# A change to a kernel

A Trainium2 kernel in Tile for eight cores. Each change is traced through the code before it is run; then its result is given, and at the end why.

## The inputs

From the reference program:

~~~python
kernel_name = 'mk_xattn_ffn_d1_seqx_r8_701e8e'
~~~

The reference program's inputs, by name, type and shape, before any split over the cores:

~~~text
x: bfloat16 [4, 256, 256]
ctx_2048: bfloat16 [4, 256, 256]
mask_BxS2_ff1: bfloat16 [4, 256]
L0_xattn_Wq: bfloat16 [256, 256]
L0_xattn_bq: bfloat16 [256]
L0_xattn_Wk: bfloat16 [256, 256]
L0_xattn_bk: bfloat16 [256]
L0_xattn_Wv: bfloat16 [256, 256]
L0_xattn_bv: bfloat16 [256]
L0_xattn_Wqf: bfloat16 [64, 16]
L0_xattn_Wkf: bfloat16 [64, 16]
L0_xattn_Wo: bfloat16 [256, 256]
L0_xattn_bo: bfloat16 [256]
L0_ffn_gate_w: bfloat16 [256, 8]
L0_ffn_w1: bfloat16 [8, 256, 1024]
L0_ffn_b1: bfloat16 [8, 1024]
L0_ffn_w2: bfloat16 [8, 1024, 256]
L0_ffn_b2: bfloat16 [8, 256]
L0_ffn_wd: bfloat16 [8, 256, 32]
L0_ffn_wu: bfloat16 [8, 32, 256]
L0_ffn_sw1: bfloat16 [256, 1024]
L0_ffn_sb1: bfloat16 [1024]
L0_ffn_sw2: bfloat16 [1024, 256]
L0_ffn_sb2: bfloat16 [256]
L0_ffn_swd: bfloat16 [256, 32]
L0_ffn_swu: bfloat16 [32, 256]
~~~

## The kernel

This version passes the check below.

~~~python
import numpy as np
import ml_dtypes
from concourse import mybir
from concourse.masks import make_identity
F32 = mybir.dt.float32
BF = mybir.dt.bfloat16
ALU = mybir.AluOpType
ACT = mybir.ActivationFunctionType
ALL = ("core_a", "core_b", "hbm")
PAIR = ("core_a", "core_b")
GROUPS = [list(range(8))]
CAP = 160
NS = 2 * CAP
NA = 128
NB = NS - NA
def input_shard_spec():
    spec = {
        "x": (PAIR, "hbm", None),
        "ctx_2048": (PAIR, None, None),
        "mask_BxS2_ff1": (PAIR, None),
    }
    for n in ("w1", "w2", "wd", "wu"):
        spec["L0_ffn_" + n] = (ALL, None, None)
    for n in ("b1", "b2"):
        spec["L0_ffn_" + n] = (ALL, None)
    return spec
def _const_b():
    p = np.arange(128)
    center = np.concatenate([np.eye(256) - 1.0 / 256, np.zeros((256, 1)), np.full((256, 1), 1.0 / 256)], axis=1)
    tri = (p[:, None] <= p[None, :]).astype(np.float64)
    pos = np.arange(CAP) + 1
    slot = np.concatenate([pos[:128], -pos[:128], pos[128:], -pos[128:]])
    iota = np.broadcast_to(slot[None, :], (128, NS))
    ipart = np.stack([slot[0:128], slot[128:256], np.tile(slot[256:320], 2)], axis=1)
    eps = np.zeros((128, 8, 17))
    hi = float(np.float32(1e-8).astype(ml_dtypes.bfloat16))
    eps[0, :, 16] = hi
    eps[1, :, 16] = 1e-8 - hi
    vcol = np.zeros((128, 1))
    root = float(np.sqrt(256 * 1e-5))
    vcol[0] = float(np.float32(root).astype(ml_dtypes.bfloat16))
    vcol[1] = root - vcol[0]
    return np.concatenate([center[0:128], center[128:256], tri, iota, eps.reshape(128, 136), ipart, vcol], axis=1).astype(ml_dtypes.bfloat16)
def kernel(tc, ins, outs):
    nc = tc.nc
    W = {k.replace("L0_xattn_", "").replace("L0_ffn_", ""): v for k, v in ins.items()}
    cb_d = nc.inline_tensor(_const_b(), name="cst_b")
    with tc.sbuf_pool(name="sb", bufs=1) as sb, tc.psum_pool(name="psp", bufs=8) as pp:
        def T(shape, dt, name):
            return sb.tile(shape, dt, name=name)
        comm = dict(
            every=T([128, 8, 256], BF, "every"),
            oh=T([128, 8, 2], BF, "oh"),
            slots=nc.dram_tensor("slot_rows", [8, 128], BF),
            yA=T([128, 8, 256], BF, "yAall"),
            yB=T([128, 8, 256], BF, "yBall"),
            yC=T([128, 9, 256], BF, "yCall"),
            ofull=T([128, 8, 256], BF, "ofull"),
        )
        ET = mybir.EngineType
        warm = T([128, 512], BF, "warm")
        nc.vector.memset(warm[:], 0.0)
        ident = T([128, 128], BF, "ident")
        eps = T([128, 1], F32, "eps")
        nc.gpsimd.memset(eps[:], 1e-5)
        scr = T([128, 2], F32, "scr")
        nc.scalar.activation(out=scr[:, 0:1], in_=eps[:], func=ACT.Sqrt)
        with (
            tc.collective(replica_groups=GROUPS, shared_outs=[v[:] for v in comm.values()], sems=11) as cc,
            tc.manual_schedule(engines={ET.PE, ET.Activation, ET.DVE, ET.Pool, ET.SP}),
        ):
            _body(tc, nc, ins, outs[0], W, cb_d, sb, pp, T, comm, cc, warm, eps, scr, ident)
def _body(tc, nc, ins, out, W, cb_d, sb, pp, T, comm, cc, warm, eps, scr, ident):
    every, oh, slots = comm["every"], comm["oh"], comm["slots"]
    yAall, yBall, yCall, ofull = comm["yA"], comm["yB"], comm["yC"], comm["ofull"]
    PE, DVE, SC, PL = nc.tensor, nc.vector, nc.scalar, nc.gpsimd
    def ps(name, dt=F32):
        return pp.tile([128, 512 if dt == F32 else 1024], dt, tag="ps", name=name)
    def bcast(sem, dst, src, **kw):
        cc.remote_dma_broadcast_einops(dst[:], src[:], remote_sem=cc.sems[sem], **kw)
        cc.wait_inc(cc.sems[sem], 16, acquire=[dst[:]])
    AG = dict(repeat="R p f -> S p R f")
    A2A = dict(rearrange="R p S f -> S p R f")
    cb = T([128, 516 + 128 + NS + 140], BF, "cb")
    ctx = T([128, 2, 256], BF, "ctx")
    x = T([128, 256], BF, "x")
    wk = T([128, 2, 256], BF, "wk")
    wq = T([128, 2, 256], BF, "wq")
    wv = T([128, 2, 256], BF, "wv")
    wo = T([128, 2, 256], BF, "wo")
    wf = T([64, 2, 16], BF, "wf")
    bk = T([128, 2], BF, "bk")
    bq = T([128, 2], BF, "bq")
    boc = T([128, 2], BF, "boc")
    msk = T([128, 2], BF, "msk")
    gw = T([128, 2, 8], BF, "gw")
    w1 = T([128, 2, 1024], BF, "w1")
    w2 = T([128, 8, 256], BF, "w2")
    b1 = T([128, 8], BF, "b1")
    b1z = T([128, 1024], BF, "b1z")
    sw1 = T([128, 2, 1024], BF, "sw1")
    sw2 = T([128, 8, 256], BF, "sw2")
    sb1 = T([128, 8], BF, "sb1")
    bvz = T([128, 256], BF, "bvz")
    wd = T([128, 2, 128], BF, "wd")
    wu = T([128, 256], BF, "wu")
    swd = T([128, 2, 128], BF, "swd")
    swu = T([128, 256], BF, "swu")
    Z = T([128, 2, 8, 128], BF, "Z")
    def two(a):
        return a.rearrange("(t p) d -> p t d", p=128)
    def half(a, w):
        return a[128 * w:128 * w + 128].rearrange("(t p) -> p t", p=64)
    def col(a):
        return a.rearrange("(t p) -> p t", p=128)
    ones3 = T([128, 192], BF, "ones3")
    ones = ones3[:, 0:128]
    make_identity(nc, ident[:])
    DVE.memset(Z[:], 0.0)
    DVE.memset(bvz[:], 0.0)
    hd = T([128, NS], BF, "hd")
    hsd = T([128, 128], BF, "hsd")
    for t in (b1z, swd, wd, swu, wu):
        DVE.memset(t[:], 0.0)
    DVE.memset(ones3[:], 1.0)
    ebase = T([128, 8], F32, "ebase")
    DVE.memset(ebase[:], float(np.e))
    for o, i in (
        (ctx[:], two(ins["ctx_2048"][0, :, :])),
        (wk[:], two(W["Wk"][:, :])),
        (wf[:, 0, :], W["Wkf"][:, :]),
        (wf[:, 1, :], W["Wqf"][:, :]),
        (x[:], ins["x"][0, :, :]),
        (wv[:], two(W["Wv"][:, :])),
        (wq[:], two(W["Wq"][:, :])),
        (cb[:], cb_d[:, :]),
        (wo[:], two(W["Wo"][:, :])),
        (bvz[0:1, :], W["bv"][:].unsqueeze(0)),
        (sw1[:], two(W["sw1"][:, :])),
    ):
        nc.sync.dma_start(out=o, in_=i)
    for o, i in (
        (bk[:], col(W["bk"][:])),
        (msk[:], col(ins["mask_BxS2_ff1"][0, :])),
        (bq[0:64], half(W["bq"], 0)),
        (bq[64:128], half(W["bq"], 1)),
        (boc[:], col(W["bo"][:])),
        (gw[:], two(W["gate_w"][:, :])),
    ):
        PL.dma_start(out=o, in_=i)
    msk32 = T([128, 2], F32, "msk32")
    PL.tensor_copy(out=msk32[:], in_=msk[:])
    vext = T([128, 2, 16, 17], BF, "vext")
    PL.tensor_copy(out=vext[:, :, :, 16], in_=msk[:].unsqueeze(2).to_broadcast([128, 2, 16]))
    id32 = T([128, 128], F32, "id32")
    sp = T([128, 16, 8], BF, "sp")
    PL.tensor_copy(out=id32[:], in_=ident[:])
    PL.memset(sp[:], 0.0)
    for t in (hd, hsd):
        PL.memset(t[:], 0.0)
        PL.memset(t[32:33, :], 1.0)
    for o, i in (
        (b1z[0:1, :], W["b1"][0, :].unsqueeze(0)),
        (sb1[:], col(W["sb1"][:])),
        (swd[:, :, 0:32], two(W["swd"][:, :])),
        (w1[:], two(W["w1"][0, :, :])),
        (wd[:, :, 0:32], two(W["wd"][0, :, :])),
        (b1[:], col(W["b1"][0, :])),
        (w2[:], two(W["w2"][0, :, :])),
        (wu[0:32, :], W["wu"][0, :, :]),
        (wu[32:33, :], W["b2"][0, :].unsqueeze(0)),
        (sw2[:], two(W["sw2"][:, :])),
        (swu[0:32, :], W["swu"][:, :]),
        (swu[32:33, :], W["sb2"][:].unsqueeze(0)),
    ):
        nc.sync.dma_start(out=o, in_=i)
    def fill(n, cols=512):
        wm = ps("warm_ps")
        for _ in range(n):
            PE.matmul(wm[:, 0:cols], lhsT=warm[:, 0:128], rhs=warm[:, 0:cols], start=True, stop=True)
    fill(4)
    cen = [cb[:, 0:258], cb[:, 258:516]]
    tri = cb[:, 516:644]
    iota = cb[:, 644:644 + NS]
    epsr = cb[:, 644 + NS:780 + NS]
    vcol = cb[:, 783 + NS:784 + NS]
    ipart = cb[:, 780 + NS:783 + NS]
    def zfill(k, cp):
        zf = Z[0:64, k].rearrange("p a b -> p (a b)")
        diag = zf[:, 0:1008].rearrange("p (a b) -> p a b", b=144)[:, :, 0:16]
        cp(out=diag, in_=wf[:, k, :].unsqueeze(1).to_broadcast([64, 7, 16]))
        cp(out=Z[0:64, k, 7, 112:128], in_=wf[:, k, :])
    def bd_mm(k):
        t = ps("bd_ps", BF)
        for h in range(8):
            c = (h % 4) * 128 + (h // 4) * 64 if k else h * 64
            PE.matmul(t[:, c:c + 64], lhsT=Z[:, k, h, :], rhs=ident[:, 0:64], is_transpose=True, start=True, stop=True)
        return t
    def relu(o, i, eng):
        if eng is SC:
            SC.activation(out=o, in_=i, func=ACT.Relu)
        else:
            DVE.tensor_scalar(out=o, in0=i, scalar1=0.0, scalar2=None, op0=ALU.max)
    def bias(o, i, b, eng):
        if eng is SC:
            SC.activation(out=o, in_=i, func=ACT.Identity, bias=b)
        else:
            DVE.tensor_scalar(out=o, in0=i, scalar1=b, scalar2=None, op0=ALU.add)
    def tp(w, name, heads=True):
        t = ps("tp_" + name, BF)
        for a in range(2):
            for b in range(2):
                o = t[:, b * 256:(b + 1) * 256]
                o = o.rearrange("p (t w x) -> p w t x", t=2, w=2)[:, a] if heads else o[:, a * 128:(a + 1) * 128]
                PE.transpose(o, w[:, a, b * 128:(b + 1) * 128], ident[:])
        return t
    def tpe(t, name):
        o = T([128, 2, 256], BF, "T_" + name)
        DVE.tensor_copy(out=o[:], in_=t[:, 0:512].rearrange("p (a b) -> p a b", a=2))
        return o
    zfill(0, SC.copy)
    tp_ctx = tp(ctx, "ctx", False)
    ctxT = tpe(tp_ctx, "ctx")
    tp_wk = tp(wk, "wk", False)
    wkT = T([128, 2, 256], BF, "T_wk")
    for o in range(2):
        DVE.tensor_copy(out=wkT[:, :, o * 128:o * 128 + 128], in_=tp_wk[:, 0:512].rearrange("p (a b) -> p a b", a=2)[:, :, o * 128:o * 128 + 128])
    zfill(1, SC.copy)
    bd0_ps = bd_mm(0)
    bdk = T([128, 512], BF, "bd0")
    SC.copy(out=bdk[:], in_=bd0_ps[:, 0:512])
    mv1 = T([128, 2], F32, "ln1_mv")
    st1 = T([128, 6], F32, "ln1_st")
    DVE.bn_stats(out=st1[:], in_=x[:])
    DVE.bn_aggr(out=mv1[:], in_=st1[:])
    kT = T([128, 2, 256], BF, "kT")
    for o in range(2):
        t = ps("kt")
        for i in range(2):
            PE.matmul(t[:, 0:256], lhsT=wkT[:, i, o * 128:(o + 1) * 128], rhs=ctxT[:, i, :], start=i == 0, stop=i == 1)
        bias(kT[:, o, :], t[:, 0:256], bk[:, o:o + 1], DVE if o else SC)
    sd1 = T([128, 1], F32, "ln1_sd")
    rs1 = T([128, 1], F32, "ln1_rs")
    SC.activation(out=sd1[:], in_=mv1[:, 1:2], func=ACT.Sqrt, bias=eps[:])
    tp_wv = tp(wv, "wv", False)
    DVE.reciprocal(out=rs1[:], in_=sd1[:])
    xn = T([128, 256], BF, "xn")
    DVE.tensor_scalar(out=xn[:], in0=x[:], scalar1=mv1[:, 0:1], scalar2=rs1[:], op0=ALU.subtract, op1=ALU.mult)
    wvT = tpe(tp_wv, "wv")
    kp = T([128, 2, 1024], BF, "kp")
    def keyfeat(n, g, eng):
        t = ps("kp_ps")
        PE.matmul(t[:, 0:512], lhsT=kT[:, g, n * 128:(n + 1) * 128], rhs=bdk[:], start=True, stop=True)
        relu(kp[:, n].rearrange("p (j w f) -> p w j f", w=2, f=64)[:, g], t[:].rearrange("p (j f) -> p j f", f=64), eng)
    keyfeat(0, 0, SC)
    keyfeat(1, 0, DVE)
    keyfeat(0, 1, SC)
    keyfeat(1, 1, SC)
    bd1_ps = bd_mm(1)
    tp_xn = ps("tp_xn", BF)
    for i in range(2):
        PE.transpose(tp_xn[:, i * 128:(i + 1) * 128], xn[:, i * 128:(i + 1) * 128], ident[:])
    tp_wq = tp(wq, "wq")
    xnT = T([128, 2, 128], BF, "T_xn")
    DVE.tensor_copy(out=xnT[:], in_=tp_xn[:, 0:256].rearrange("p (a b) -> p a b", a=2))
    wqT = tpe(tp_wq, "wq")
    for n in range(2):
        t = ps("v_ps")
        o = t[:, 0:256]
        PE.matmul(o, lhsT=ones, rhs=bvz[:], start=True, stop=False)
        for i in range(2):
            PE.matmul(o, lhsT=ctxT[:, i, n * 128:(n + 1) * 128], rhs=wvT[:, i, :], start=False, stop=i == 1)
        vo, vi = vext[:, n, :, 0:16].rearrange("p (j w) c -> p w j c", w=2), o.rearrange("p (w j c) -> p w j c", w=2, c=16)
        if n:
            DVE.tensor_scalar(out=vo, in0=vi, scalar1=msk[:, n:n + 1], scalar2=None, op0=ALU.mult)
        else:
            SC.activation(out=vo, in_=vi, func=ACT.Copy, scale=msk32[:, n:n + 1])
    bdq = T([128, 512], BF, "bd1")
    DVE.tensor_copy(out=bdq[:], in_=bd1_ps[:, 0:512])
    qT = T([128, 2, 128], BF, "qT")
    for o in range(2):
        t = ps("qt")
        for i in range(2):
            PE.matmul(t[:, 0:128], lhsT=wqT[:, i, o * 128:(o + 1) * 128], rhs=xnT[:, i, :], start=i == 0, stop=i == 1)
        bias(qT[:, o, :], t[:, 0:128], bq[:, o:o + 1], SC)
    qp = T([128, 8, 128], BF, "qp")
    def queryfeat(lo, hi, eng):
        t = ps("qp_ps")
        for p in range(lo, hi):
            PE.matmul(t[:, (p - lo) * 128:(p - lo + 1) * 128], lhsT=bdq[:, (p % 4) * 128:(p % 4 + 1) * 128], rhs=qT[:, p // 4, :], start=True, stop=True)
        relu(qp[:, lo:hi, :], t[:, 0:128 * (hi - lo)].rearrange("p (a b) -> p a b", b=128), eng)
    kv = [ps("kv0"), ps("kv1")]
    kvhi = T([128, 2, 136], BF, "kvhi")
    kvlo = T([128, 2, 136], BF, "kvlo")
    for b in range(2):
        for j in range(4):
            p = b * 4 + j
            for n in range(2):
                PE.matmul(kv[b][:, j * 34:(j + 1) * 34], lhsT=kp[:, n, p * 128:(p + 1) * 128], rhs=vext[:, n, 2 * p:2 * p + 2, :].rearrange("p a b -> p (a b)"), start=n == 0, stop=n == 1)
    for b in range(2):
        DVE.tensor_copy(out=kvhi[:, b, :], in_=kv[b][:, 0:136])
    for b in range(2):
        DVE.tensor_tensor(out=kvlo[:, b, :], in0=kv[b][:, 0:136], in1=kvhi[:, b, :], op=ALU.subtract)
    queryfeat(0, 4, SC)
    queryfeat(4, 6, DVE)
    queryfeat(6, 8, SC)
    t = ps("tp_xT", BF)
    for i in range(2):
        PE.transpose(t[:, i * 128:(i + 1) * 128], x[:, i * 128:(i + 1) * 128], ident[:])
    xT = T([128, 2, 128], BF, "T_xT")
    DVE.tensor_copy(out=xT[:], in_=t[:, 0:256].rearrange("p (a b) -> p a b", a=2))
    gwc_ps = ps("gwc_ps")
    for i in range(2):
        for o in range(2):
            PE.matmul(gwc_ps[:, i * 8:(i + 1) * 8], lhsT=cen[o][:, i * 128:(i + 1) * 128], rhs=gw[:, o, :], start=o == 0, stop=o == 1)
    gwhl = T([128, 2, 16], BF, "gwhl")
    gwv = gwc_ps[:, 0:16].rearrange("p (a b) -> p a b", a=2)
    woT = T([128, 2, 258], BF, "woTc")
    for g in range(2):
        t = ps("wo_ps")
        for o in range(2):
            PE.matmul(t[:, 0:258], lhsT=wo[:, o, g * 128:(g + 1) * 128], rhs=cen[o], start=o == 0, stop=o == 1)
        SC.copy(out=woT[:, g, :], in_=t[:, 0:258])
    DVE.tensor_copy(out=gwhl[:, :, 0:8], in_=gwv)
    DVE.tensor_tensor(out=gwhl[:, :, 8:16], in0=gwv, in1=gwhl[:, :, 0:8], op=ALU.subtract)
    nm = [ps("num_ps0"), ps("num_ps1")]
    for t in nm:
        PE.matmul(t[:, 0:136], lhsT=ones, rhs=epsr, start=True, stop=False)
    for kvx in (kvhi, kvlo):
        for b in range(2):
            for j in range(4):
                for hh in range(2):
                    p = b * 4 + j
                    rows = slice(64 * hh, 64 * hh + 64)
                    PE.matmul(nm[hh][:, p * 17:p * 17 + 17], lhsT=qp[rows, p, :], rhs=kvx[rows, b, j * 34 + hh * 17:j * 34 + hh * 17 + 17], start=False, stop=p == 7 and kvx is kvlo)
    g2_ps = ps("g2_ps")
    for i in range(2):
        for k in range(2):
            for o in range(2):
                PE.matmul(g2_ps[:, i * 8:(i + 1) * 8], lhsT=wo[:, o, i * 128:(i + 1) * 128], rhs=gwhl[:, o, k * 8:(k + 1) * 8], start=k + o == 0, stop=k + o == 2)
    g2 = T([128, 16], F32, "g2")
    SC.copy(out=g2[:], in_=g2_ps[:, 0:16])
    lg_ps = ps("lg_ps")
    x1_ps = ps("x1_ps")
    for i in range(2):
        PE.matmul(x1_ps[:, 0:258], lhsT=xT[:, i, :], rhs=cen[i], start=i == 0, stop=False)
        PE.matmul(x1_ps[:, 0:258], lhsT=boc[:, i:i + 1].to_broadcast([128, 128]), rhs=cen[i], start=False, stop=False)
    PE.matmul(x1_ps[:, 256:257], lhsT=ones, rhs=vcol, start=False, stop=False)
    def lg_early():
        for i in range(2):
            for k in range(2):
                PE.matmul(lg_ps[:, 0:8], lhsT=xT[:, i, :], rhs=gwhl[:, i, k * 8:(k + 1) * 8], start=i + k == 0, stop=False)
                PE.matmul(lg_ps[:, 0:8], lhsT=boc[:, i:i + 1].to_broadcast([128, 128]), rhs=gwhl[:, i, k * 8:(k + 1) * 8], start=False, stop=False)
    rden = T([128, 2, 8], F32, "rden")
    attn = T([128, 256], F32, "attn")
    attnv = attn[:].rearrange("p (h j c) -> p h j c", h=2, c=16)
    attnT = T([128, 2, 128], BF, "attnT")
    attnT32 = T([128, 2, 128], F32, "attnT32")
    for hh in range(2):
        nv = nm[hh][:, 0:136].rearrange("p (h c) -> p h c", c=17)
        DVE.reciprocal(out=rden[:, hh, :], in_=nv[:, :, 16])
    for hh in range(2):
        nv = nm[hh][:, 0:136].rearrange("p (h c) -> p h c", c=17)
        DVE.tensor_tensor(out=attnv[:, hh], in0=nv[:, :, 0:16], in1=rden[:, hh, :].unsqueeze(2).to_broadcast([128, 8, 16]), op=ALU.mult)
    at = []
    for g in range(2):
        t = ps("at_ps")
        PE.transpose(t[:, 0:128], attn[:, g * 128:(g + 1) * 128], id32[:])
        at.append(t)
    SC.copy(out=attnT[:, 0, :], in_=at[0][:, 0:128])
    DVE.tensor_copy(out=attnT[:, 1, :], in_=at[1][:, 0:128])
    SC.copy(out=attnT32[:, 0, :], in_=at[0][:, 0:128])
    DVE.tensor_copy(out=attnT32[:, 1, :], in_=at[1][:, 0:128])
    lg_early()
    for g in range(2):
        PE.matmul(x1_ps[:, 0:258], lhsT=attnT[:, g, :], rhs=woT[:, g, :], start=False, stop=g == 1)
    for i in range(2):
        PE.matmul(lg_ps[:, 0:8], lhsT=attnT32[:, i, :], rhs=g2[:, i * 8:(i + 1) * 8], start=False, stop=i == 1)
    sq = T([128, 257], BF, "sq")
    ssq = T([128, 1], F32, "ssq")
    SC.activation(out=sq[:], in_=x1_ps[:, 0:257], func=ACT.Square, accum_out=ssq[:])
    sd2 = T([128, 1], F32, "sd2")
    SC.activation(out=sd2[:], in_=ssq[:], func=ACT.Sqrt, scale=1.0 / 256)
    rs2 = T([128, 1], F32, "rs2")
    mx = T([128, 8], F32, "mx")
    DVE.max(out=mx[:], in_=lg_ps[:, 0:8])
    pay = T([128, 8, 2], BF, "pay")
    xn2 = T([128, 256], BF, "xn2")
    mcol = T([128, 1], F32, "mcol")
    DVE.tensor_copy(out=mcol[:], in_=x1_ps[:, 257:258])
    DVE.reciprocal(out=rs2[:], in_=sd2[:])
    DVE.tensor_tensor(out=pay[:], in0=lg_ps[:, 0:8].unsqueeze(2).to_broadcast([128, 8, 2]), in1=mx[:, 0:2].unsqueeze(1).to_broadcast([128, 8, 2]), op=ALU.is_equal)
    bcast(0, oh, pay, **A2A)
    for f in range(2):
        SC.activation(out=xn2[:, f * 128:f * 128 + 128], in_=x1_ps[:, f * 128:f * 128 + 128], func=ACT.Copy, scale=rs2[:])
    x1 = T([128, 256], F32, "x1")
    SC.activation(out=x1[:], in_=x1_ps[:, 0:256], func=ACT.Identity, bias=mcol[:])
    for f in range(2):
        cols = slice(f * 128, f * 128 + 128)
        cc.remote_dma_broadcast_einops(every[:, :, cols], xn2[:, cols], remote_sem=cc.sems[1 + 5 * f], **AG)
        cc.wait_inc(cc.sems[1 + 5 * f], 16, acquire=[every[:, :, cols]])
    SC.activation(out=scr[:, 1:2], in_=sd2[:], func=ACT.Gelu)
    dl = T([128, 8], F32, "dl")
    DVE.tensor_scalar(out=dl[:], in0=lg_ps[:, 0:8], scalar1=mx[:, 0:1], scalar2=rs2[:], op0=ALU.subtract, op1=ALU.mult)
    ex = T([128, 8], F32, "ex")
    sx = T([128, 1], F32, "sx")
    rsx = T([128, 1], F32, "rsx")
    PL.tensor_tensor(out=ex[:], in0=ebase[:], in1=dl[:], op=ALU.pow)
    GR = [(0, NA, 4), (NA, NB, 2)]
    hps = {}
    def prefill(gi, q):
        o, n, grp = GR[gi]
        t = hps[gi, q] = ps("h_ps")
        for j in range(grp):
            i = q * grp + j
            PE.matmul(t[:, j * n:(j + 1) * n], lhsT=b1z[:, i * 128:(i + 1) * 128], rhs=ones3[:, 0:n], start=j == 0, stop=False)
    prefill(0, 0)
    prefill(0, 1)
    fill(1)
    xn2T = T([128, 2, 128], BF, "T_xn2")
    for i in range(2):
        t = ps("tp_xn2", BF)
        PE.transpose(t[:, 0:128], xn2[:, i * 128:(i + 1) * 128], ident[:])
        DVE.tensor_copy(out=xn2T[:, i, :], in_=t[:, 0:128])
        if i == 0:
            fill(1, 256)
    hs = T([128, 8, 128], BF, "hs")
    hs_ps = {}
    def up_mm(q, js):
        if q not in hs_ps:
            hs_ps[q] = ps("hs_ps")
        for c in range(2):
            for j in js:
                i = q * 4 + j
                PE.matmul(hs_ps[q][:, j * 128:(j + 1) * 128], lhsT=sw1[:, c, i * 128:(i + 1) * 128], rhs=xn2T[:, c, :], start=c + j == 0, stop=c + j == 4)
    def up_act(q, js=range(4)):
        for j in js:
            i = q * 4 + j
            SC.activation(out=hs[:, i, :], in_=hs_ps[q][:, j * 128:(j + 1) * 128], func=ACT.Gelu, bias=sb1[:, i:i + 1])
    cum_ps = ps("cum_ps")
    ohf = oh[:].rearrange("p r k -> p (r k)")
    PE.matmul(cum_ps[:, 0:16], lhsT=tri, rhs=ohf, start=True, stop=False)
    for d in range(1, 8):
        PE.matmul(cum_ps[:, 2 * d:16], lhsT=ones, rhs=ohf[:, 0:16 - 2 * d], start=False, stop=d == 7)
    cumv = cum_ps[:, 0:16].rearrange("p (r k) -> p r k", k=2)
    wc = T([128, 8, 2], F32, "wcum")
    DVE.tensor_tensor(out=wc[:], in0=cumv, in1=oh[:], op=ALU.mult)
    s2 = T([128, 8, 1], F32, "s2")
    DVE.tensor_tensor(out=s2[:, :, 0], in0=wc[:, :, 0], in1=wc[:, :, 1], op=ALU.subtract)
    up_mm(0, range(4))
    up_act(0)
    up_mm(1, range(4))
    up_act(1, range(2))
    PM = T([128, 8, NS], BF, "PM")
    xd = T([128, 2, NS], BF, "xd")
    sp_ps = ps("sp_ps", BF)
    spT = T([16, 128], BF, "spT")
    p_d = nc.dram_tensor("p_rows", [8, 128], BF)
    spb = T([128, 2, 8, 128], BF, "spb")
    def rows_out():
        nc.sync.dma_start(out=p_d[:, :], in_=spT[8:16, :])
        cc.remote_dma_broadcast_einops(slots[:, :], spT[0:8, :], remote_sem=cc.sems[2], rearrange="R S f -> S R f")
        cc.wait_inc(cc.sems[2], 16, acquire=[slots[:, :]])
        for k, d in enumerate((slots, p_d)):
            nc.sync.dma_start(out=spb[:, k].rearrange("p e t -> p (e t)"), in_=d[:, :].rearrange("k t -> (k t)").unsqueeze(0).to_broadcast([128, 1024]))
    BLK = (1, 0, 2, 3, 4, 5, 6, 7)
    xd_ps = [ps("xd_ps0"), ps("xd_ps1")]
    def dispatch(f, rs):
        for i in rs:
            r = BLK[i]
            n = NS if r else 256
            PE.matmul(xd_ps[f][:, 0:n], lhsT=every[:, r, f * 128:(f + 1) * 128], rhs=PM[:, r, 0:n], start=i == 0, stop=i == 7)
    hsd_ps = ps("hsd_ps")
    for c in range(2):
        PE.matmul(hsd_ps[:, 0:128], lhsT=swd[:, c, :], rhs=xn2T[:, c, :], start=c == 0, stop=c == 1)
    for r in BLK:
        n = NS if r else 256
        DVE.tensor_scalar(out=PM[:, r, 0:n], in0=iota[:, 0:n], scalar1=s2[:, r, :], scalar2=None, op0=ALU.is_equal)
        if r == 3:
            DVE.tensor_copy(out=sp[:, 0, :], in_=s2[:, :, 0])
            DVE.reduce_sum(out=sx[:], in_=ex[:], axis=mybir.AxisListType.X)
        if r == 4:
            DVE.reciprocal(out=rsx[:], in_=sx[:])
        if r == 5:
            DVE.tensor_scalar(out=sp[:, 1, :], in0=ex[:], scalar1=rsx[:], scalar2=5.0, op0=ALU.mult, op1=ALU.mult)
    dispatch(0, range(4))
    dispatch(1, range(2))
    dispatch(0, range(4, 6))
    dispatch(1, range(2, 3))
    PE.transpose(sp_ps[:, 0:128], sp[:].rearrange("p k e -> p (k e)"), ident[:])
    DVE.tensor_copy(out=spT[:], in_=sp_ps[0:16, 0:128])
    up_act(1, range(2, 4))
    rows_out()
    dispatch(0, range(6, 7))
    dispatch(0, range(7, 8))
    dispatch(1, range(3, 4))
    dispatch(1, range(4, 8))
    SC.copy(out=xd[:, 0, :], in_=xd_ps[0][:, 0:NS])
    SC.activation(out=hsd[0:32, :], in_=hsd_ps[0:32, 0:128], func=ACT.Gelu)
    DVE.tensor_copy(out=xd[:, 1, 0:NA], in_=xd_ps[1][:, 0:NA])
    DVE.tensor_copy(out=xd[:, 1, NA:NS], in_=xd_ps[1][:, NA:NS])
    x1sw = T([128, 256], F32, "x1sw")
    half_of = [slice(0, 64), slice(64, 128)]
    c_ps = {}
    ALLC, LOC, HIC = slice(0, 256), slice(0, 128), slice(128, 256)
    ACCS = {"h0": (0, 0, ALLC), "h0x": (0, 1, ALLC), "h1a": (1, 1, LOC), "h1b": (1, 1, HIC), "h1bx": (1, 0, HIC)}
    def shared_down():
        for a in ACCS:
            c_ps[a] = ps("c_ps")
        for i in range(9):
            for a in ("h0", "h1a", "h1b"):
                h, w, cols = ACCS[a]
                PE.matmul(c_ps[a][half_of[w], cols], lhsT=hs[:, i, half_of[h]] if i < 8 else hsd[:, half_of[h]], rhs=(sw2[:, i] if i < 8 else swu)[:, cols], start=i == 0, stop=False)
    PT = []
    for k in range(3):
        d = T([128, 8 if k < 2 else 4, 128], BF, "PT%d" % k)
        PT.append(d)
    spbv = spb[:].rearrange("p k (e two) t -> p k two e t", two=2)
    for w in range(2):
        SC.copy(out=x1sw[half_of[w]], in_=x1[half_of[1 - w]])
    def retmat(k, lo, hi):
        if k < 2:
            e = slice(lo, hi)
            DVE.scalar_tensor_tensor(out=PT[k][:, e], in0=spb[:, 0, e], scalar=ipart[:, k:k + 1], in1=spb[:, 1, e], op0=ALU.is_equal, op1=ALU.mult)
        else:
            for c in range(lo, hi):
                w, h = c % 2, c // 2
                p, t = slice(64 * w, 64 * w + 64), slice(64 * h, 64 * h + 64)
                DVE.scalar_tensor_tensor(out=PT[2][p, :, t], in0=spbv[p, 0, w, :, t], scalar=ipart[p, 2:3], in1=spbv[p, 1, w, :, t], op0=ALU.is_equal, op1=ALU.mult)
    hsb = [T([128, 8, NA], BF, "hA"), T([128, 8, NB], BF, "hB")]
    def up_half(gi, q, c):
        o, n, grp = GR[gi]
        for j in range(grp):
            i = q * grp + j
            PE.matmul(hps[gi, q][:, j * n:(j + 1) * n], lhsT=w1[:, c, i * 128:(i + 1) * 128], rhs=xd[:, c, o:o + n], start=False, stop=j == grp - 1 and c == 1)
        if c:
            SC.activation(out=hsb[gi][:, q * grp:(q + 1) * grp, :], in_=hps[gi, q][:, 0:grp * n].rearrange("p (a b) -> p a b", a=grp), func=ACT.Gelu)
    def up(gi, q):
        o, n, grp = GR[gi]
        t = ps("h_ps")
        for j in range(grp):
            i = q * grp + j
            for c in range(2):
                PE.matmul(t[:, j * n:(j + 1) * n], lhsT=w1[:, c, i * 128:(i + 1) * 128], rhs=xd[:, c, o:o + n], start=c == 0, stop=c == 1)
        for j in range(grp):
            i = q * grp + j
            SC.activation(out=hsb[gi][:, i, :], in_=t[:, j * n:(j + 1) * n], func=ACT.Gelu, bias=b1[:, i:i + 1])
    def down(name):
        gi = int(name != "A")
        if name == "C":
            t = ps("y_ps")
            for i in range(4):
                for w in range(2):
                    PE.matmul(t[64 * w:64 * w + 64, 0:256], lhsT=hsb[1][:, 4 * w + i, 128:192], rhs=w2[:, 4 * w + i, :], start=i == 0, stop=i == 3 and w == 1)
            PE.matmul(t[0:64, 0:256], lhsT=hd[:, 256:320], rhs=wu[:], start=False, stop=True)
            ya = T([128, 256], F32, "yCa")
            y = T([128, 256], BF, "yC")
            SC.copy(out=ya[64:128, :], in_=t[0:64, 0:256])
            DVE.tensor_tensor(out=y[64:128, :], in0=t[64:128, 0:256], in1=ya[64:128, :], op=ALU.add)
            ys[name] = y[64:128, :]
            return
        so = lo = 0
        t = ps("y_ps")
        PE.matmul(t[:, 0:256], lhsT=hd[:, GR[gi][0] + so:GR[gi][0] + so + 128], rhs=wu[:], start=True, stop=False)
        for i in range(8):
            PE.matmul(t[:, 0:256], lhsT=hsb[gi][:, i, so:so + 128], rhs=w2[:, i, :], start=False, stop=i == 7)
        y = T([128, 256], BF, "y" + name)
        for f in range(2):
            (DVE.tensor_copy if name == "A" else SC.copy)(out=y[:, f * 128:f * 128 + 128], in_=t[:, f * 128:f * 128 + 128])
        ys[name] = y[lo:128, :]
    ys = {}
    def send():
        for arm in tc.SwitchCoreId([mybir.EngineType.Pool], n=128):
            odd = arm.logical % 2
            for sem, dst, src in ((3, yAall, ys["A"]), (4, yBall, ys["B"])):
                for f in range(2):
                    cols = slice(f * 128, f * 128 + 128)
                    cc.remote_dma_broadcast_einops(dst[:, :, cols], src[:, cols], remote_sem=cc.sems[sem], **AG)
                cc.wait_inc(cc.sems[sem], 32, acquire=[dst[:]])
            cc.remote_dma_broadcast_einops(yCall[64 * odd:64 * odd + 64, 1 - odd:9 - odd, :], ys["C"], remote_sem=cc.sems[5], **AG)
            cc.wait_inc(cc.sems[5], 16, acquire=[yCall[:]])
    for c in range(2):
        for q in range(2):
            up_half(0, q, c)
    hd_ps = ps("hd_ps")
    for c in range(2):
        PE.matmul(hd_ps[:, 0:NS], lhsT=wd[:, c, :], rhs=xd[:, c, :], start=c == 0, stop=c == 1)
    SC.activation(out=hd[0:32, :], in_=hd_ps[0:32, 0:NS], func=ACT.Gelu)
    for q in range(3):
        up(1, q)
    down("A")
    up(1, 3)
    retmat(0, 0, 8)
    retmat(1, 0, 8)
    down("B")
    down("C")
    retmat(2, 0, 4)
    shared_down()
    send()
    tmp = T([128, 256], F32, "ctmp")
    fin = T([128, 256], BF, "fin")
    srcs = (yAall[:], yBall[:], yCall[:, 1:9:2, :])
    ov = out[:, :, :].flatten().rearrange("(r p f) -> p r f", r=8, p=128)
    half_of = [slice(0, 64), slice(64, 128)]
    def run(acc, k, lo, hi):
        return [(acc, k, e) for e in range(lo, hi)]
    queue = [
        run("h0", 0, 0, 4) + run("h1bx", 0, 0, 8) + run("h0", 1, 0, 4) + run("h1bx", 1, 0, 2) + run("h0", 2, 0, 4) + run("h1bx", 1, 2, 6),
        run("h0x", 0, 4, 8) + run("h1a", 0, 0, 8) + run("h0x", 1, 4, 8) + run("h1b", 1, 6, 8) + run("h1a", 1, 0, 8) + run("h1a", 2, 0, 4) + run("h1b", 2, 0, 4),
    ]
    left = {a: sum(q[0] == a for qs in queue for q in qs) for a in ACCS}
    begun = {"h0", "h1a", "h1b"}
    def combine(acc, k, e):
        h, w, cols = ACCS[acc]
        left[acc] -= 1
        rows, out_rows = half_of[w], half_of[h]
        PE.matmul(c_ps[acc][rows, cols], lhsT=PT[k][:, e, out_rows], rhs=srcs[k][:, e, cols], start=acc not in begun, stop=not left[acc])
        begun.add(acc)
        if left[acc]:
            return
        if w != h:
            o, add = tmp[out_rows, cols], x1sw[rows, cols]
        else:
            o, add = fin[out_rows, cols], (x1 if acc == "h1a" else tmp)[out_rows, cols]
        DVE.scalar_tensor_tensor(out=o, in0=c_ps[acc][rows, cols], scalar=0.2, in1=add, op0=ALU.mult, op1=ALU.add)
    spent = [2, 0]
    while queue[0] or queue[1]:
        w = 0 if queue[0] and (not queue[1] or spent[0] <= spent[1]) else 1
        job = queue[w].pop(0)
        spent[w] += 2 if ACCS[job[0]][2] is ALLC else 1
        combine(*job)
    lo = 0
    for j, n in enumerate((32, 32, 36, 28)):
        rows = slice(lo, lo + n)
        lo += n
        cc.remote_dma_broadcast_einops(ofull[rows], fin[rows], remote_sem=cc.sems[7 + j], **AG)
        cc.wait_inc(cc.sems[7 + j], 16, acquire=[ofull[rows]])
        nc.sync.dma_start(out=ov[rows], in_=ofull[rows])
~~~

## The check

Each version is built for the chip and then run in the instruction-level simulator with its race detector on. The run must end, and the outputs must be finite and agree with the reference within bounds. A version can fail by a data race, a semaphore race, a deadlock, NaN or inf, wrong values, a read of memory that it has not written, or a refusal by the build. The simulator fills memory that was never written with NaN and refuses most reads of bytes that still belong to an earlier tile. Tile gives a tile its slot at its first write; tiles of one tag take their slots in the order in which the code first writes them, while other ready work may be reordered; a deadlock over slots is found when the kernel is built. The race detector takes semaphore waits and drains, with what follows from them, as order. Queue order serves between TensorE's matmuls and transposes, except in the row-tile case below; on another engine it does not order a compute instruction's write after an earlier compute instruction's read, whatever the distance. It also counts as data races, when nothing orders them, two engines on one PSUM bank and 32-partition quadrant, reads included; two matmuls from different row tiles of one tiling mode into one bank and quadrant; and two Pool instructions in which different Q7 cores both read or both write the same 16 partitions, the cores being counted from each operand's start partition. A wait on an engine's compute instruction covers its earlier compute instructions. Most reads of SBUF or PSUM bytes last written under another tensor's name are refused, padding included.

## Change 1, to the kernel above

~~~diff
--- before.py
+++ after.py
@@ -605,8 +605,8 @@
     def run(acc, k, lo, hi):
         return [(acc, k, e) for e in range(lo, hi)]
     queue = [
-        run("h0", 0, 0, 4) + run("h1bx", 0, 0, 8) + run("h0", 1, 0, 4) + run("h1bx", 1, 0, 2) + run("h0", 2, 0, 4) + run("h1bx", 1, 2, 6),
-        run("h0x", 0, 4, 8) + run("h1a", 0, 0, 8) + run("h0x", 1, 4, 8) + run("h1b", 1, 6, 8) + run("h1a", 1, 0, 8) + run("h1a", 2, 0, 4) + run("h1b", 2, 0, 4),
+        run("h0", 0, 0, 4) + run("h1bx", 0, 0, 8) + run("h0", 1, 0, 4) + run("h0", 2, 0, 4) + run("h1bx", 1, 0, 6),
+        run("h0x", 0, 4, 8) + run("h1a", 0, 0, 8) + run("h0x", 1, 4, 8) + run("h1b", 1, 6, 8) + run("h1a", 1, 0, 8) + run("h1b", 2, 0, 4) + run("h1a", 2, 0, 4),
     ]
     left = {a: sum(q[0] == a for qs in queue for q in qs) for a in ACCS}
     begun = {"h0", "h1a", "h1b"}
~~~

### Trace

1. The diff has one hunk, altering both lists of `queue`. In list 0 the `h1bx` jobs for `k=1` become one run, `0..6`, moved behind `h0` for `k=2`. In list 1 the `k=2` runs swap, so `h1b` now comes before `h1a`. The touched objects are the five `c_ps` banks, `PT`, `srcs`, and (through the closing job of each accumulator) `tmp`, `fin`, `x1sw` and `x1`. No tag, shape or semaphore changes.

2. Job counts decide `left`, and so the `stop` flag. `h1bx`: old 8+2+4 = 14, new 8+6 = 14, with the same (k, e) pairs. `h0` stays 4+4+4 = 12. `h1b` stays 2+4 = 6 and `h1a` 8+8+4 = 20. The sums cover the same terms.

3. Do the `start` flags still open each group once? `begun = {"h0", "h1a", "h1b"}` were opened by `shared_down()`. The first `h0x` is `(h0x,0,4)` and the first `h1bx` is `(h1bx,0,0)`; both get `start=True`, as before. Each accumulator has its own `ps` tile, hence its own bank, so one group's first matmul cannot clear another's bits; the Trainium skill's PSUM page bounds that clearing to the bank and the quadrants written. This closes.

4. Ordering between accumulators comes from the closing step. For `w != h` the closing job writes `tmp`: `h0x` writes `tmp[0:64, 0:256]`, and `h1bx` writes `tmp[64:128, 128:256]`. For `w == h` it writes `fin`: `h0` reads `tmp[0:64]`, `h1b` reads `tmp[64:128, 128:256]`, and `h1a` reads `x1[64:128, 0:128]`. So `h0x` must close before `h0`, and `h1bx` before `h1b`, in emission order, because `tc.manual_schedule` lists DVE and a dependency is traced from the order of the code.

5. The interleave is run by hand with `spent = [2, 0]`, costs of 2 for `ALLC` and 1 otherwise, and ties going to list 0. First trips: 2 <= 0 is false, so list 1 issues `(h0x,0,4)`, giving spent [2,2]. Then list 0 issues `(h0,0,0)`, giving [4,2], and list 1 issues `(h0x,0,5)`, giving [4,4].
 List 0 start values: `h0` k0 from 2 to 10, `h1bx` k0 from 10 to 18, `h0` k1 from 18 to 26, `h0` k2 from 26 to 34, then `h1bx` k1 at 34, 35, 36, 37, 38, 39.
 List 1 start values: `h0x` from 0 to 8, `h1a` from 8 to 16, `h0x` from 16 to 24, `h1b` k1 from 24 to 26, `h1a` k1 from 26 to 34, `h1b` k2 at 34, 35, 36, 37, then `h1a` k2 at 38, 39, 40, 41.

6. Does `h0x` close before `h0`? The last `h0x` starts at spent[1] = 22 and is issued once spent[0] > 22. The last `h0` starts at 32 and needs spent[1] >= 32. `h0x` comes first, so `tmp[0:64]` is written before its read. This pair is safe.

7. Does `h1bx` close before `h1b`? Near the end, at spent [37,37], list 0 issues its `h1bx` job starting at 37, `(h1bx,1,3)`, giving [38,37]. Since 38 <= 37 is false, list 1 issues its job starting at 37, `(h1b,2,3)`. That is the sixth and last `h1b` job, so `left["h1b"]` reaches 0. Two `h1bx` jobs, `(h1bx,1,4)` and `(h1bx,1,5)`, still wait in list 0.

8. At that point the code emits the DVE instruction with `in1=tmp[64:128, 128:256]`. Only the `h1bx` closing step writes those bytes, and it comes later: at [38,38] `(h1bx,1,4)`, then `h1a`, then `(h1bx,1,5)` at [39,39], whose closing step writes `tmp`. `tmp` has its slot already, from the `h0x` write to partitions 0 to 63, but partitions 64 to 127 of columns 128 to 255 have never been written.

9. Does the old order confirm this reading? There the last `h1b` started at 41, while spent[0] ended at 40, so list 0 was empty and `h1bx` had closed. The swap of `h1a` and `h1b` takes away that slack of four.

10. Remaining places: `h1a` closing last reads only `x1`, written long before. The final sends take `fin[rows]` after the loop. The later write of `tmp` after the early read is traced as a dependency of one tile, so no separate race is shown.

11. Weighed: the early read of `tmp[64:128, 128:256]` is fixed by the emission order, on every schedule. Its bytes were never written. The forecast is a read of unwritten memory, with NaN as the nearest other label.

Verdict before the run: it reads memory that it has not written, or goes out of bounds (chance of passing: 3 in 100).

### Result

The version read memory that it had not written, or went out of bounds.

~~~text
concourse.bass_interp.WorkerFailure: Worker process crashed during simulation: 2 (exit code 1), 3 (exit code 1), 4 (exit code 1), 5 (exit code 1), 6 (exit code 1), 7 (exit code 1), 8 (exit code 1)
Worker 2 raised RuntimeError: Attempt to read data for sbuf tensor ctmp_1763 (id: 107) accessed memory that's uninitialized
(The other workers' errors are in this exception's `raised`, and on stderr.)
~~~

## Trying a fix

Steps 7 and 8 found it: `ctmp_1763` is `tmp`, whose partitions 64 to 127 are read when `h1b` closes at 37, before `h1bx` closes at 39. A repair can reverse those closings; shifting `spent` does so and keeps both new lists.

~~~diff
--- before.py
+++ after.py
@@ -624,5 +624,5 @@
             o, add = fin[out_rows, cols], (x1 if acc == "h1a" else tmp)[out_rows, cols]
         DVE.scalar_tensor_tensor(out=o, in0=c_ps[acc][rows, cols], scalar=0.2, in1=add, op0=ALU.mult, op1=ALU.add)
-    spent = [2, 0]
+    spent = [0, 2]
     while queue[0] or queue[1]:
         w = 0 if queue[0] and (not queue[1] or spent[0] <= spent[1]) else 1
~~~

List 0 now starts its last `h1bx` job at 37 and then is empty; list 1 starts its last `h1b` at 39, so `tmp[64:128, 128:256]` is written first. The last `h0x` starts at 24, the last `h0` at 30, so that pair also holds. Job counts and the five banks are unchanged, and `h0x` still first writes its bank before `h1bx`. The altered interleave, with two `h0` jobs first, brings only a small risk of a hidden fault. Chance of passing: 94 in 100.

The patched version passed the check.

The pass agrees with the recounted order: the last `h1bx` job starts at 37 and the last `h1b` at 39, as far apart as before the change. The patch cures the fault and keeps both new lists; it gives up the lead that `[2, 0]` gave list 1. The order still rests on that count, since nothing in `combine` checks it. The patched version was not run on a chip.

## Why change 1 failed

In `combine` an accumulator's DVE step is emitted as soon as `left[acc]` reaches 0, so `queue` and `spent` together decide which step comes first. Before the change `h1a` ran ahead of `h1b` for `k=2`, which put the last `h1b` job at 41, after list 0 had ended at 40. By the code a chip would add whatever those bytes held and send wrong rows of `fin`; not run.

The trace in hindsight. The forecast was right. Step 7 decided it by running the interleave to [38,37], and step 8 tied the early read to bytes with a single writer; both recount correctly.

Step 9 errs in "that slack of four". Four is how far the swap moved the last `h1b` job, from 41 to 37. The margin in the passing kernel was two: the last `h1bx` job started at 39. The patched version has the same margin of two, from 37 to 39.

Step 4 leans on `tc.manual_schedule` to say that emission order fixes the outcome; the printed lines do not define it, and the result agrees.

To carry over. When jobs are reordered in a queue whose last job per accumulator emits a follow-up step, recompute where each accumulator closes and check that every step writing a shared temporary is emitted before the step reading it.
